# A change to a kernel

A Trainium2 kernel in raw Bass. Each change is traced through the code before it is run; then its result is given, and at the end why.

## The inputs

From the reference program:

~~~python
kernel_name = 'mk_vit_tower_postln_d4_tok_img1024_r4_0de6cd'
~~~

The reference program's inputs, by name, type and shape:

~~~text
x: float32 [32, 3, 96, 96]
L0_tok_W: float32 [256, 768]
L0_tok_b: float32 [256]
L0_tok_cls_token: float32 [1, 1, 256]
L0_tok_pos_embedding: float32 [1, 37, 256]
L0_attn_Wq: float32 [256, 256]
L0_attn_Wk: float32 [256, 256]
L0_attn_Wv: float32 [256, 256]
L0_attn_Wout: float32 [256, 256]
L0_attn_bout: float32 [256]
L0_ffn_Wr: float32 [256, 8]
L0_ffn_Wg: float32 [8, 256, 512]
L0_ffn_Wu: float32 [8, 256, 512]
L0_ffn_Wd: float32 [8, 512, 256]
L1_attn_splat_positions: float32 [64, 256]
L1_attn_splat_log_scales: float32 [64]
L1_attn_splat_amplitudes: float32 [64]
L1_attn_Wv: float32 [256, 256]
L1_attn_Wo: float32 [256, 256]
L1_ffn_w_gate: float32 [16, 256]
L1_ffn_w1_e: float32 [16, 128, 256]
L1_ffn_w3_e: float32 [16, 128, 256]
L1_ffn_w2_e: float32 [16, 256, 128]
L1_ffn_w1_s: float32 [256, 256]
L1_ffn_w3_s: float32 [256, 256]
L1_ffn_w2_s: float32 [256, 256]
L2_attn_Wq: float32 [256, 256]
L2_attn_Wk: float32 [256, 256]
L2_attn_Wv: float32 [256, 256]
L2_attn_Wf1: float32 [256, 32]
L2_attn_Wf2: float32 [32, 512]
L2_attn_Wg1: float32 [256, 32]
L2_attn_Wg2: float32 [32, 256]
L2_attn_Wo: float32 [256, 256]
L2_attn_norm_w: float32 [256]
L2_ffn_w_gate: int32 [768, 256]
L2_ffn_w_up: int32 [768, 256]
L2_ffn_w_down: int32 [256, 768]
L3_attn_Wqkv_w: float32 [768, 256]
L3_attn_Wqkv_b: float32 [768]
L3_attn_conv_w: float32 [256, 256, 3]
L3_attn_conv_b: float32 [256]
L3_attn_out_w: float32 [256, 256]
L3_attn_out_b: float32 [256]
L3_ffn_r1_w: float32 [128, 262]
L3_ffn_r1_b: float32 [128]
L3_ffn_r2_w: float32 [32, 128]
L3_ffn_w_up: float32 [32, 1024, 256]
L3_ffn_w_down: float32 [32, 256, 512]
L3_ffn_a_up: float32 [16, 256, 256]
L3_ffn_a_down: float32 [16, 256, 128]
~~~

## The kernel

This version passes the check below. Parts that the changes do not touch are left out, as marked.

~~~python
from contextlib import ExitStack
import numpy as np
import concourse.bass as bass
from concourse import mybir
F32 = mybir.dt.float32
I32 = mybir.dt.int32
U32 = mybir.dt.uint32
ALU = mybir.AluOpType
ACT = mybir.ActivationFunctionType
AX = mybir.AxisListType.X
P = 128
B = 32
T = 37
SP = 64
D = 256
KD = D // P
NG = 4
GI = B // NG
GN = GI * T
NT = B * T
# ... lines 21 to 31 left out
NJ = sum(b * n for _, b, n, _ in BLOCKS) + T % 2
NR = sum(max(0, min(b, T - c)) for _, b, _, _ in BLOCKS for c in range(b, T, 2 * b)) + T
LN_EPS = 1e-5
CONST = {}
def build_constants():
# ... lines 37 to 54 left out
    both = lambda f: np.stack([valid & f(*x) for x in lefts], 1)
    parts["left"] = both(lambda lv, j, c: (t > j) & (t < c))
    parts["pick_left"] = both(lambda lv, j, c: t == j)
    parts["right"] = np.stack([valid & (t >= c) & (t <= t_) for lv, t_, c in rights], 1)
    parts["pick_right"] = np.stack([valid & (t == t_) for lv, t_, c in rights], 1)
    parts["head_mean"] = (r[:, None] // 32 == r[None, :] // 32) / 32.0
    parts["pair_mask"] = mask
    parts["head_rows"] = r[:, None] // HD == np.arange(8)[None, :]
    parts["pair_rows"] = r[:, None] // SP == np.arange(2 * HD)[None, :] // HD
    parts["not_before"] = -1.0 * (r[:, None] >= r[None, :])
    parts["slot_base"] = np.broadcast_to(SP * np.arange(32), (P, 32))
    parts["tail"] = np.stack([r < B * T % P, -3.0 * (r >= B * T % P)], 1)
    parts["tril4"] = np.broadcast_to((np.arange(4)[None, :] < np.arange(4)[:, None]).reshape(1, 16), (P, 16))
    at = 0
    out = []
    for name, a in parts.items():
        a = np.asarray(a, np.float32)
# ... lines 72 to 74 left out
    return np.ascontiguousarray(np.concatenate(out, 1))
CONSTS = build_constants()
def bcast(ap, at, n):
    dims = list(ap.ap)
    return bass.AP(ap.tensor, ap.offset, dims[:at + 1] + [[0, n]] + dims[at + 1:])
def tower(nc, inp, out, scratch):
    ctx = ExitStack()
    with ctx:
        def sb(name, shape, dt=F32):
            return ctx.enter_context(nc.sbuf_tensor(name, shape, dt))
        def sem(name):
            return ctx.enter_context(nc.semaphore(name))
        hP = sb("hP", [P, KD, B, SP])
        acc = sb("acc", [P, KD, NT])
        xc = sb("xc", [P, KD, NT])
        rs = sb("rs", [P, NT])
        aT = sb("aT", [P, KD, B, CP])
        ring = sb("ring", [P, 2, RING])
        cst = sb("cst", [P, CONSTS.shape[1]])
        wA = sb("wA", [P, WA])
        arena = sb("arena", [P, AR])
        spare = sb("spare", [P, SPARE])
        zcol = sb("zcol", [P, 1])
        epscol = sb("epscol", [P, 1])
        PS = ctx.enter_context(nc.psum_tensor("PS", [P, 8, 512], F32))
# ... lines 100 to 112 left out
        def hpair(k, p):
            return hP[:, k, 2 * p:2 * p + 2, :].rearrange("q a t -> q (a t)")
# ... lines 115 to 120 left out
        pads_zeroed = sem("pads_zeroed")
# ... lines 122 to 141 left out
        def block_before(eng, n):
            eng.wait_ge(h_ready, NG * (n + 1))
        NH = B // 4
        RES_END = {0: NH, 2: NH + NG, 4: NH + 2 * NG, 6: 2 * NH + 2 * NG}
        def ln_pe(layer):
            pe = nc.tensor
            if layer % 2:
                pe.wait_ge(ffn_acc, FFN_END[layer])
            else:
                pe.wait_ge(res_ready, RES_END[layer])
            for g in range(NG):
                for k in range(KD):
                    mm = pe.matmul(PS[:, g, 0:GN], const("mean"), acc[:, k, g * GN:(g + 1) * GN],
                                   start=(k == 0), stop=(k == KD - 1))
                mm.then_inc(mean_ready, 1)
            for g in range(NG):
                pe.wait_ge(sq_ready, NG * layer + g + 1)
                for k in range(KD):
                    mm = pe.matmul(PS[:, NG + g, 0:GN], const("mean"), acc[:, k, g * GN:(g + 1) * GN],
                                   start=(k == 0), stop=(k == KD - 1))
                mm.then_inc(var_ready, 1)
        def ln_dve(layer):
            v = nc.vector
            for g in range(NG):
                n = NG * layer + g + 1
                sl = slice(g * GN, (g + 1) * GN)
                v.wait_ge(mean_ready, n)
                v.tensor_tensor(xc[:, :, sl], acc[:, :, sl], bcast(PS[:, g, 0:GN], 0, KD),
                                ALU.subtract).then_inc(xc_ready, 1)
            for g in range(NG):
                n = NG * layer + g + 1
                sl = slice(g * GN, (g + 1) * GN)
                v.wait_ge(xc_ready, n)
                v.wait_ge(rstd_ready, n)
                for k in range(KD):
                    ins = v.tensor_tensor(hgroup(k, g), compact(xc[:, k, sl]), compact(rs[:, sl]), ALU.mult)
                ins.then_inc(h_ready, 1)
        def ln_act(layer):
            a = nc.scalar
            for g in range(NG):
                n = NG * layer + g + 1
                sl = slice(g * GN, (g + 1) * GN)
                a.wait_ge(xc_ready, n)
                a.activation(acc[:, :, sl], xc[:, :, sl], ACT.Square).then_inc(sq_ready, 1)
            for g in range(NG):
                n = NG * layer + g + 1
                sl = slice(g * GN, (g + 1) * GN)
                a.wait_ge(var_ready, n)
                ins = a.activation(rs[:, sl], PS[:, NG + g, 0:GN], ACT.Ln, bias=epscol[:, 0:1])
            act_then(ins)
            for g in range(NG):
                sl = slice(g * GN, (g + 1) * GN)
                a.activation(rs[:, sl], rs[:, sl], ACT.Exp, scale=-0.5).then_inc(rstd_ready, 1)
        def per(ap, n):
            return bass.AP(ap.tensor, ap.offset, list(ap.ap) + [[0, n]])
        def start_sync():
            nc.sync.dma_start(cst[:, :], inp["consts"]).then_inc(cst_loaded, 16)
        def start_pool():
            pool = nc.gpsimd
            pool.memset(hP[:, :, :, :], 0.0).then_inc(pads_zeroed, 1)
# ... lines 202 to 212 stand in the diff
        tok_side = tw(2 * (T + 2)).rearrange("q (k n) -> q k n", k=2)
        tok_pos = arena[:, 4 * 6 * GT:4 * 6 * GT + 2 * T].rearrange("q (k n) -> q k n", k=2)
        tok_x = arena[:, 0:4 * 6 * GT].rearrange("q (g k n) -> q g k n", g=4, k=6)
        x_loaded = [sem(f"x_loaded{g}") for g in range(NG)]
        tok_ready = sem("tok_ready")
        def tok_sync():
            sp = nc.sync
            sp.dma_start(wA[:, 0:6 * D + 2 * (T + 2)], inp["tok_w"]).then_inc(wA_loaded, 16)
            for g in range(NG):
                sp.dma_start(tok_x[:, g].rearrange("q k n -> q (k n)"), inp["patches"][g]).then_inc(x_loaded[g], 16)
# ... lines 223 to 258 left out
        def project_dve(bias):
            v = nc.vector
            for g in range(NG):
                proj_count["n"] += 1
                v.wait_ge(proj_ready, proj_count["n"])
                for c in range(KD):
                    ins = v.scalar_tensor_tensor(out=compact(acc[:, c, g * GN:(g + 1) * GN]),
# ... lines 266 to 268 left out
        HN = 4 * T
        ma = carve(arena, AR)
        q_s = ma(2 * NT).rearrange("q (c n) -> q c n", c=2)
# ... lines 272 to 311 left out
        CHUNK, CHUNK_BANK, CHUNK_PREV, CHUNK_READ = {}, {}, {}, {}
        for m in range(2):
# ... lines 314 to 323 left out
            for (kind, j), bank in zip(keys, banks):
# ... lines 325 to 327 left out
                CHUNK_BANK[key] = bank
                CHUNK_PREV[key] = last.get(bank)
                last[bank] = key
# ... lines 331 to 334 left out
                else:
                    CHUNK_READ[key] = (heads_read, 1 + sum(s is heads_read for s, _ in CHUNK_READ.values()))
        PROLOGUE_LAST = {4: ("v", 1), 5: ("k", 2), 6: ("q", 2)}
        def await_read(eng, m, kind, j):
            s, n = CHUNK_READ[m, kind, j]
            eng.wait_ge(s, n)
        def await_keys(eng, m, j):
            eng.wait_ge(keys_spread, m * NH + j + 1)
# ... lines 343 to 355 left out
        def attention_pe(m, wq, wk, wv, wo, conv):
# ... lines 357 to 361 left out
            def heads(kind, j, w):
                bank = begin(kind, j)
# ... lines 364 to 368 left out
            def value_rows(j):
                bank = begin("v", j)
# ... lines 371 to 377 left out
            def convolve(j):
                bank = begin("c", j)
# ... lines 380 to 387 left out
            def project(j):
                bank = begin("o", j)
# ... lines 390 to 467 left out
        def attention_act(m, bias):
# ... lines 469 to 472 left out
            def evacuate_turned(n):
# ... lines 474 to 476 left out
                src = PS[:, 4:6, :].rearrange("q b (m i t) -> q (b m) i t", m=4, i=2)
                a.activation(pt_s, src[:, :, :, 0:T], ACT.Copy).then_inc(pt_ready, 1)
            def evacuate_heads(kind, j):
                key = (m, kind, j)
                a.wait_ge(chunk_ready, CHUNK[key] + 1)
                src = PS[:, CHUNK_BANK[key], 0:2 * HN].rearrange("q (c i t) -> q c i t", c=2, i=4)
# ... lines 483 to 489 left out
                if bias is None:
                    a.activation(dst, src, ACT.Identity, bias=zcol[:, 0:1], scale=scale).then_inc(heads_read, 1)
                else:
                    a.activation(dst[:, 0], src[:, 0], ACT.Identity, bias=bias[:, b:b + 1], scale=scale)
                    a.activation(dst[:, 1], src[:, 1], ACT.Identity, bias=bias[:, b + 1:b + 2],
# ... lines 495 to 526 left out
        def attention_dve(m, vbias, obias):
            v = nc.vector
            def shift(n):
                src = PS[:, 2 * (n % 2):2 * (n % 2) + 2, 0:8 * T].rearrange("q b (h j) -> q b h j", h=8)
# ... lines 531 to 535 left out
                if m:
                    dve_then(v.tensor_tensor(dst.rearrange("q (b h) j -> q b h j", b=2), src,
# ... lines 538 to 540 left out
                else:
                    dve_then(v.tensor_reduce(mx.rearrange("q (b h) -> q b h", b=2), src, AX, ALU.max))
                    v.tensor_tensor(dst.rearrange("q (b h) j -> q b h j", b=2), src,
# ... lines 544 to 565 left out
            def residual(j):
                v.wait_ge(chunk_ready, CHUNK[m, "o", j] + 1)
                for c in range(KD):
                    ins = v.scalar_tensor_tensor(out=acc[:, c, j * HN:(j + 1) * HN].rearrange("q (i t) -> q i t", i=4),
# ... lines 570 to 603 left out
        a0_wv = w0(512).rearrange("q (k n) -> q k n", k=2)
        a0_wo = w0(512).rearrange("q (k n) -> q k n", k=2)
        a0_b = w0(2)
        attn0_loaded = sem("attn0_loaded")
        rows_cleared = sem("rows_cleared")
        def block0_loads():
# ... lines 610 to 616 stand in the diff
            block_before(nc.tensor, 0)
            nc.tensor.wait_ge(attn0_loaded, 16)
            attention_pe(0, a0_wq, a0_wk, a0_wv, a0_wo, None)
            ln_pe(0)
        def block0_act():
            block_before(nc.scalar, 0)
            attention_act(0, None)
            ln_act(0)
        def block0_dve():
            block_before(nc.vector, 0)
            nc.vector.wait_ge(attn0_loaded, 16)
            attention_dve(0, None, a0_b)
            ln_dve(0)
# ... lines 630 to 632 left out
        tmp = fa(4 * GN).rearrange("q (s c n) -> q s c n", s=2, c=2)
        cb = fa(2 * NT).rearrange("q (s n) -> q s n", s=2)
        FA = fa.at
        ffn_up = sem("ffn_up")
        ffn_sg = sem("ffn_sg")
        ffn_hid = sem("ffn_hid")
        ffn_down = sem("ffn_down")
        ffn_out = sem("ffn_out")
        ffn_acc = sem("ffn_acc")
        ring_full = [sem(f"ring_full{i}") for i in range(2)]
# ... lines 643 to 648 stand in the diff
            FFN_STEP[n], FFN_OG[n], FFN_RING[n], FFN_CB[n] = count
            count[0] += e * NG * u
            count[1] += e * NG
            count[2] += e // 2 if w else 0
            count[3] += e // 2 if w else 0
            FFN_END[n] = count[1]
# ... lines 655 to 657 left out
        def ffn_loop(eng, n, body):
            body(0, True)
            if FFN[n][0] > 2:
                with eng.Fori(1, FFN[n][0] // 2) as i:
                    body(i, False)
        def ffn_sync(n, wait_combine):
            sp = nc.sync
            E, U, w, r = FFN[n]
# ... lines 666 to 690 stand in the diff
            S = len(order)
            def body(i, first):
                base = FFN_STEP[n] + i * S
                ogs = FFN_OG[n] + i * 2 * NG
                def out_product(x, step, ogs):
                    s, g, u = order[x]
                    pe.wait_ge(ffn_hid, step + 1)
                    if u == 0 and not (isinstance(ogs, int) and ogs + s * NG + g < 2):
                        pe.wait_ge(ffn_out, ogs + s * NG + g - 1)
                    for c in range(KD):
                        at = u * UNIT + 4 * P + c * P
                        mm = pe.matmul(PS[:, 4 + 2 * (g % 2) + c, 0:GN], ring[:, s, at:at + P], hact[:, x % 2, :],
                                       start=(u == 0), stop=(u == U - 1))
                    mm.then_inc(ffn_down, 1)
                for x, (s, g, u) in enumerate(order):
                    step = base + x
                    if g == 0 and u == 0:
                        if weights_ready:
                            weights_ready(pe)
                        else:
                            pe.wait_ge(ring_full[s], 16 * (FFN_RING[n] + i + 1))
                    if not (isinstance(step, int) and step < 2):
                        pe.wait_ge(ffn_hid, step - 1)
                    for b in range(2):
                        for k in range(KD):
                            at = u * UNIT + (2 * b + k) * P
                            mm = pe.matmul(PS[:, 2 * (x % 2) + b, 0:GN], ring[:, s, at:at + P], hgroup(k, g),
                                           start=(k == 0), stop=(k == KD - 1))
                    mm.then_inc(ffn_up, 1)
                    if x:
# ... lines 721 to 726 stand in the diff
            body.last()
        def ffn_act(n):
            a = nc.scalar
            order = ffn_order(n)
            def body(i, first):
                for x in range(len(order)):
                    step = FFN_STEP[n] + i * len(order) + x
                    a.wait_ge(ffn_up, step + 1)
                    if not (isinstance(step, int) and step < 2):
                        a.wait_ge(ffn_hid, step - 1)
                    a.activation(sg[:, x % 2, :], PS[:, 2 * (x % 2), 0:GN], ACT.Silu).then_inc(ffn_sg, 1)
            ffn_loop(a, n, body)
        def ffn_begin_dve():
            v = nc.vector
# ... lines 741 to 747 stand in the diff
            S = len(order)
            v.wait_ge(acc_begun, (n + 1) // 2)
            def body(i, first):
                def hidden(x):
                    step = FFN_STEP[n] + i * S + x
                    v.wait_ge(ffn_sg, step + 1)
                    if not (isinstance(step, int) and step < 2):
                        v.wait_ge(ffn_down, step - 1)
                    v.tensor_tensor(hact[:, x % 2, :], sg[:, x % 2, :], PS[:, 2 * (x % 2) + 1, 0:GN],
                                    ALU.mult).then_inc(ffn_hid, 1)
                def add_output(s, g, i, peeled):
                    og = FFN_OG[n] + i * 2 * NG + s * NG + g
                    sl = slice(g * GN, (g + 1) * GN)
                    v.wait_ge(ffn_down, FFN_STEP[n] + i * S + (s * NG + g + 1) * U)
                    if not (isinstance(og, int) and og < 2):
                        v.wait_ge(ffn_acc, og - 1)
                    src = PS[:, 4 + 2 * (g % 2):6 + 2 * (g % 2), 0:GN]
                    if r is None:
                        if s:
                            v.wait_ge(ffn_acc, og - 3)
                        v.tensor_tensor(tmp[:, g % 2], src, acc[:, :, sl], ALU.add).then_inc(ffn_out, 1)
# ... lines 769 to 790 stand in the diff
            steps["dve"] += 1
# ... lines 792 to 806 stand in the diff
        gate_loaded = sem("gate_loaded")
        gate_ready = sem("gate_ready")
        gate_shifted = sem("gate_shifted")
        gate_exp = sem("gate_exp")
        comb_ready = sem("comb_ready")
        combT_ready = sem("combT_ready")
        combT_copied = sem("combT_copied")
        comb_stored = sem("comb_stored")
        ga = carve(arena, AR)
        ga(FA)
        g_lg, g_gt, g_eq, g_pre, g_sel, g_rst, g_e, g_c = [ga(256) for _ in range(8)]
        g_m8 = ga(128).rearrange("q (a b) -> q a b", b=8)
        g_room, g_sum, g_rec = ga(64), ga(64), ga(64)
# ... lines 820 to 830 stand in the diff
            pe = nc.tensor
            pe.wait_ge(comb_ready, c + 1)
            for p in range(NP):
                mm = pe.transpose(PS[0:E, p // 4, (p % 4) * P:(p % 4 + 1) * P], tile3(g_c, E)[:, p, :], ident)
            mm.then_inc(combT_ready, 1)
        def combine_dve(c, E):
            v = nc.vector
            v.wait_ge(combT_ready, c + 1)
            src = PS[0:E, 0:4, :].rearrange("q b (a t) -> q (b a) t", t=SP)[:, :, 0:T]
            v.tensor_copy(g_T[0:E].rearrange("q (a t) -> q a t", t=T), src).then_inc(combT_copied, 1)
        def combine_sync(c, E):
            nc.sync.wait_ge(combT_copied, c + 1)
            nc.sync.dma_start(scratch[c, 0:E, :], g_T[0:E]).then_inc(comb_stored, 16)
            nc.sync.wait_ge(comb_stored, 16 * (c + 1))
        g0_w = gate_w[:, 0:16].rearrange("q (k e) -> q k e", k=2)
        g1_w = gate_w[:, 16:48].rearrange("q (k e) -> q k e", k=2)
        def block1_sync():
            nc.sync.dma_start(gate_w[:, :], inp["gates"]).then_inc(gate_loaded, 16)
            ffn_sync(1, lambda sp: combine_sync(0, 8))
        def block1_pe():
            block_before(nc.tensor, 1)
            nc.tensor.wait_ge(gate_loaded, 16)
            logits_pe(g0_w, 8)
            combine_pe(0, 8)
            nc.tensor.wait_ge(combT_copied, 1)
            ffn_pe(1)
            ln_pe(1)
        def block1_act():
            a = nc.scalar
            block_before(a, 1)
            a.wait_ge(gate_shifted, 1)
            a.activation(tile3(g_e, 8), tile3(g_e, 8), ACT.Exp).then_inc(gate_exp, 1)
            ffn_act(1)
            ln_act(1)
        def block1_dve():
            v = nc.vector
            block_before(v, 1)
            ffn_begin_dve()
            v.wait_ge(gate_ready, 1)
            lg, gt, eq, pre, sel, rst, e, c = [tile3(x, 8) for x in (g_lg, g_gt, g_eq, g_pre, g_sel, g_rst, g_e, g_c)]
            dve_then(v.tensor_copy(lg, PS[:, 0, 0:128].rearrange("q (a b) -> q a b", b=8)))
            choose_dve(lg, 16, 8, 2, sel, (g_m8, gt, eq, pre, g_room[:, 0:16]), rst)
            v.tensor_tensor(e, lg, per(g_m8[:, :, 0], 8), ALU.subtract).then_inc(gate_shifted, 1)
            v.wait_ge(gate_exp, 1)
            dve_then(v.tensor_tensor(c, e, sel, ALU.mult))
# ... lines 876 to 879 left out
            ffn_dve(1)
            ln_dve(1)
# ... lines 882 to 889 left out
        sp_sq = s2(2 * NT).rearrange("q (k n) -> q k n", k=2)
        sp_raw = s2(NT)
# ... lines 892 to 918 left out
        def block2_pe():
            pe = nc.tensor
            block_before(pe, 2)
# ... lines 922 to 931 left out
            for p in range(NP):
                if p >= 4:
                    pe.wait_ge(sp_v_evac, p - 3)
                for k in range(KD):
                    mm = pe.matmul(PS[:, 4 + p % 4, 0:D], hpair(k, p), sp_wv[:, k, :], start=(k == 0), stop=(k == 1))
# ... lines 937 to 976 left out
        def block2_act():
            a = nc.scalar
            block_before(a, 2)
# ... lines 980 to 985 left out
            for g in range(NG):
                a.wait_ge(sp_d2_ready, g + 1)
                sl = slice(g * GN, (g + 1) * GN)
                a.activation(sp_raw[0:S2, sl], sp_raw[0:S2, sl], ACT.Exp, scale=sp_col[0:S2, 3:4]).then_inc(sp_exp_ready, 1)
# ... lines 990 to 995 left out
        def block2_dve():
            v = nc.vector
            block_before(v, 2)
# ... lines 999 to 1036 left out
                if p >= 2:
                    v.wait_ge(sp_u_ready, p - 1)
                v.tensor_copy(sp_cb[0:S2, p % 2], per(sp_c[0:S2, 2 * p:2 * p + 2], P)).then_inc(sp_c_ready, 1)
                if p >= 2:
                    out_rows_of(p - 2)
            out_rows_of(NP - 2)
# ... lines 1043 to 1076 stand in the diff
            s4 = g_e.rearrange("q (a b) -> q a b", b=4)
            t1, gs = g_gt[:, 0:64], g_room
            dve_then(v.tensor_tensor(gs, s4[:, :, 0], s4[:, :, 1], ALU.add))
# ... lines 1080 to 1108 stand in the diff
        gs_w1 = w4(2 * M).rearrange("q (k n) -> q k n", k=2)
        gs_nw = w4(2)
        gs_wo = w4(2 * D).rearrange("q (k n) -> q k n", k=2)
        gs_w2 = w4(H8 * M)
        gs_RT = w4(2 * 4 * NR).rearrange("q (i c n) -> q i c n", i=2, c=4)
        gs_R = w4(2 * 4 * NR).rearrange("q (c i n) -> q c i n", i=2, c=4)
# ... lines 1115 to 1119 left out
        gs_q, gs_k = [s4_(2 * NT).rearrange("q (p c i t) -> q p c i t", p=NP, c=2, i=2) for _ in range(2)]
        gs_v = s4_(NP * D).rearrange("q (p n) -> q p n", p=NP)
        gs_lf, gs_s = [s4_(8 * 512).rearrange("q (x n) -> q x n", x=8) for _ in range(2)]
        gs_L = s4_(4 * 512).rearrange("q (s i n) -> q s i n", s=2, i=2)
        gs_qv = s4_(512)
        gs_A = carve(acc[:, :, :].rearrange("q k n -> q (k n)"), KD * NT)(16 * NR).rearrange(
            "q (i b c t) -> q i b c t", i=2, b=4, c=2)
        gs_qx = carve(rs, NT)(2 * 2 * 2 * NR).rearrange("q (s x n) -> q s x n", s=2, x=4)
# ... lines 1128 to 1131 left out
        gs_neg, gs_sum, gs_rec = [sx(8) for _ in range(3)]
        gs_ox = ring[:, 0, 3 * UNIT:3 * UNIT + 4 * NR].rearrange("q (x n) -> q x n", x=4)
        gs_out = ring[:, 1, 3 * UNIT:3 * UNIT + 4 * T].rearrange("q (x t) -> q x t", x=4)
        gs_rms = arena[:, 0:2 * NT].rearrange("q (c n) -> q c n", c=2)
        gs_sq = arena[:, 2 * NT:4 * NT].rearrange("q (c n) -> q c n", c=2)
# ... lines 1137 to 1166 left out
        def half(i):
            return slice(i * SP, (i + 1) * SP)
        def pair_f(x):
            return gs_t12[0:DK, 2 * x:2 * x + 2, :].rearrange("q a t -> q (a t)")
        def block4_pe():
            pe = nc.tensor
            block_before(pe, 4)
            pe.wait_ge(wA_loaded, 48 + 32)
            n = 0
            for g in range(NG):
# ... lines 1177 to 1192 left out
                for p in range(4 * g, 4 * g + 4):
                    if p >= 4:
                        pe.wait_ge(gs_v_evac, p - 3)
                    for k in range(KD):
                        mm = pe.matmul(PS[:, 4 + p % 4, 0:D], hpair(k, p), gs_wv[:, k, :], start=(k == 0),
# ... lines 1198 to 1210 left out
            def left_decays(n):
                pe.wait_ge(gs_lf_ready, n // 4 + 1)
                pe.wait_ge(gs_a, 2 * n)
                for i in range(2):
                    pe.matmul(PS[0:NJ, 4 + i, :], const("left")[half(i)], gs_lf[half(i), n % 8, :], start=True,
                              stop=True).then_inc(gs_zl, 1)
            def slot_rows(n):
                pe.wait_ge(gs_s_ready, n // 4 + 1)
                pe.wait_ge(gs_r, 2 * n)
                for i in range(2):
                    pe.matmul(PS[0:NJ, 2 + i, :], const("pick_left")[half(i)], gs_s[half(i), n % 8, :], start=True,
# ... lines 1222 to 1234 left out
            def right_decays(n):
                if n:
                    pe.wait_ge(gs_lt, 2 * n)
                for c in range(4):
                    for i in range(2):
                        mm = pe.matmul(PS[:, 6 + i, c * NR:(c + 1) * NR], gs_lf[half(i), n % 8, c * P:(c + 1) * P],
                                       const("right")[half(i)], start=True, stop=True, skip_group_check=True)
                        if c == 3:
                            mm.then_inc(gs_zr, 1)
            def slots(p):
# ... lines 1245 to 1249 left out
                for i in range(2):
                    for h in range(H8):
                        e = h % 2
                        mm = pe.matmul(PS[half(e), 2 + i, (h // 2) * NR:(h // 2 + 1) * NR],
# ... lines 1254 to 1351 left out
        def block4_act():
# ... lines 1353 to 1355 left out
            def log_forget(x):
# ... lines 1357 to 1359 left out
                bank = (5 + x) % 4 if x < 4 else 1
# ... lines 1361 to 1388 left out
            for g in range(NG):
                for c in range(KD):
                    x = 2 * g + c
                    a.wait_ge(gs_zg, x + 1)
                    a.activation(agroup(c, g), compact(PS[:, 2 + x % 2, 0:GN]), ACT.Sigmoid).then_inc(gs_gated, 1)
# ... lines 1394 to 1447 left out
            for g in range(NG):
                a.wait_ge(gs_aT, 4 * g + 4)
                sl = slice(g * GN, (g + 1) * GN)
# ... lines 1451 to 1453 left out
            for g in range(NG):
                a.wait_ge(gs_means, g + 1)
                sl = slice(g * GN, (g + 1) * GN)
                ins = a.activation(gs_rms[:, :, sl], PS[:, 2 * g:2 * g + 2, 0:GN], ACT.Ln, bias=epscol[:, 0:1])
            act_then(ins)
            for g in range(NG):
                sl = slice(g * GN, (g + 1) * GN)
                a.activation(gs_rms[:, :, sl], gs_rms[:, :, sl], ACT.Exp, scale=-0.5).then_inc(gs_rstd, 1)
# ... lines 1462 to 1554 left out
        def block4_dve():
# ... lines 1556 to 1558 left out
            def log_forget(x):
# ... lines 1560 to 1562 left out
                bank = (5 + x) % 4 if x < 4 else 1
                v.tensor_scalar(gs_s[:, x % 8, :], PS[:, bank, :], 0.0, None, ALU.min).then_inc(gs_min, 1)
# ... lines 1565 to 1592 left out
            def pairs(q):
                if q:
                    v.wait_ge(gs_o2, q)
                for i in range(2):
                    v.wait_ge(gs_b, 2 * q + i + 1)
                    src = PS[0:NJ, 4 * i:4 * i + 2, 0:4 * NR].rearrange("q b (h t) -> q b h t", h=4)
                    v.tensor_tensor(gs_B[0:NJ, i], src, bcast(bcast(const("pair_mask")[0:NJ, :], 0, 4), 0, 2),
                                    ALU.mult).then_inc(gs_bm, 1)
            def masked(n):
                v.wait_ge(gs_at, 4 * n + 4)
                v.wait_ge(gs_slots, 2 * n)
                for i in range(2):
                    src = PS[0:NJ, 4:8, 2 * i * NR:2 * (i + 1) * NR].rearrange("q b (c t) -> q b c t", c=2)
# ... lines 1606 to 1639 left out
            for g in range(NG):
                v.wait_ge(gs_rstd, g + 1)
                sl = slice(g * GN, (g + 1) * GN)
# ... lines 1643 to 1651 left out
        def block5_sync():
            nc.sync.wait_ge(ffn_down, FFN_STEP[5])
# ... lines 1654 to 1660 left out
        def block5_pe():
            block_before(nc.tensor, 5)
            ffn_pe(5, lambda pe: pe.wait_ge(dequantized, 2))
# ... lines 1664 to 1709 left out
        NTL = len(TILES)
# ... lines 1711 to 1786 left out
        def block7_sync():
            sp = nc.sync
            sp.wait_ge(h_ready, NG * 6)
            sp.dma_start(wA[:, r7_at:r7_end], inp["router"]).then_inc(gate_loaded, 16)
            for dst, row in ((r1m, 0), (r1z, 5)):
                sp.dma_start(dst, inp["router_stats"][row:row + 1, :].broadcast_to([P, P])).then_inc(gate_loaded, 16)
            sp.dma_start(r1s[0:5, :], inp["router_stats"][0:5, :]).then_inc(gate_loaded, 16)
            def expert_up(x, e):
                src = inp["experts"][bass.ds(e, 1)].rearrange("a q n -> q (a n)")
                sp.dma_start(ex_w[x][:, 0:UPW], src[:, 0:UPW]).then_inc(ex_full[x], 16)
            def expert_down(x, e):
                src = inp["experts"][bass.ds(e, 1)].rearrange("a q n -> q (a n)")
                sp.dma_start(ex_w[x][:, UPW:RING], src[:, UPW:RING]).then_inc(ex_down_full[x], 16)
            def adapter(y, K):
                src = inp["ffn3"][bass.ds(K, 1)].rearrange("a q n -> q (a n)")
                sp.dma_start(ad_w[:, y, :], src).then_inc(ad_full[y], 16)
            sp.wait_ge(ffn_down, FFN_STEPS)
# ... lines 1804 to 1808 left out
            sp.wait_ge(res_ready, RES_END[6])
# ... lines 1810 to 1812 left out
            sp.wait_ge(rows_scattered, 16 * 2 * NTL)
            src = inp["rows"].rearrange("(j q) d -> q j d", q=P)
            for x in range(4):
                sp.dma_start(xg[:, 4 * x:4 * x + 4], src[:, 4 * x:4 * x + 4]).then_inc(xg_loaded[x], 16)
            def pair_up(y, K):
                sp.wait_ge(ex_up, K - 1)
                for b in range(2):
                    expert_up(2 * y + b, 2 * K + b)
            def pair_down(y, K):
                sp.wait_ge(ex_down, 2 * K - 2)
# ... lines 1823 to 1826 left out
            def store_rows(y, J):
                sp.wait_ge(ex_out, J + 1)
                sp.dma_start(inp["yrows"][bass.ds(J * P, P), :], ye[:, y, :]).then_inc(ye_stored[y], 16)
# ... lines 1830 to 1841 left out
            for h, tiles in enumerate(HALVES):
                sp.wait_ge(router_dve, ROUTER["out%d" % h])
                full = [i for i, n in tiles if n == P]
                rws = out_rows[full[0] * P:(full[-1] + 1) * P, :].rearrange("(i q) d -> q i d", q=P)
                sp.dma_start(rws, X[:, full[0]:full[-1] + 1]).then_inc(all_stored, 16)
                for i, n in tiles:
                    if n < P:
                        sp.dma_start(out_rows[i * P:i * P + n, :], X[0:n, i, :]).then_inc(all_stored, 16)
            sp.wait_ge(all_stored, 16 * 3)
        def flat(banks, n):
            return [(b, min(512, n - 512 * j)) for j, b in enumerate(banks)]
        def block7_pe():
# ... lines 1854 to 1865 left out
            for g in range(NG):
                sl = slice(g * GN, (g + 1) * GN)
# ... lines 1868 to 1876 left out
            for g in range(NG):
                sl = slice(g * GN, (g + 1) * GN)
                pe.matmul(PS[:, 4 + g, 0:GN], r1s[0:5, :], statT[0:5, sl], start=False, stop=True).then_inc(r_h1p, 1)
# ... lines 1880 to 1953 left out
            def body(i, first):
                for y in range(2):
                    J = 2 * i + y
# ... lines 1957 to 1969 left out
        def block7_act():
# ... lines 1971 to 1992 left out
            def body(i, first):
                for y in range(2):
                    J = 2 * i + y
# ... lines 1996 to 2012 left out
        def block7_pool():
# ... lines 2014 to 2022 left out
            def body(i, first):
                for y in range(2):
                    J = 2 * i + y
                    if not first:
                        po.wait_ge(ad_up, J - 1)
                    src = xe[:, bass.ds(po.snap(J * D) if not first else J * D, D)]
                    po.tensor_copy(ex_x[:, y].rearrange("q k n -> q (k n)"), src).then_inc(ex_x_ready, 1)
# ... lines 2030 to 2041 left out
        def block7_dve():
# ... lines 2043 to 2086 left out
            pr, score, weight, sel, gt, eq, pre, rst, t8, kept, slot, rank = small
# ... lines 2088 to 2105 left out
            S = lambda x: x[0:E7]
# ... lines 2107 to 2123 left out
            before = [PS[:, 5 + j, 0:NTL * E7].rearrange("q (e i) -> q e i", i=NTL) for j in range(2)]
            dve_then(v.tensor_scalar(room7, PS[:, 7, 0:E7], -1.0, float(CAP), ALU.mult, ALU.add))
            v.tensor_tensor(turned(pre), before[1], per(room7, NTL), ALU.is_lt)
            dve_then(v.tensor_tensor(turned(slot), before[1], per(room7, NTL), ALU.min))
            v.tensor_tensor(eq, eq, pre, ALU.mult)
            dve_then(v.tensor_tensor(turned(slot), turned(slot), before[0], ALU.add))
            v.tensor_tensor(slot, slot, bcast(const("slot_base"), 0, NTL), ALU.add)
            dve_then(v.tensor_tensor(turned(kept), turned(eq), marks[:, 0], ALU.add))
            flat2 = lambda x: x.rearrange("q i e -> q (i e)")
            dve_then(v.tensor_tensor_scan(flat2(rank), flat2(rst), flat2(kept), 0.0, ALU.mult, ALU.add))
            v.tensor_reduce(c7[:, 0, :], kept, AX, ALU.add)
            dve_then(v.tensor_tensor(rank, rank, kept, ALU.mult))
            for k in range(2):
                v.scalar_tensor_tensor(out=gt, in0=rank, scalar=k + 1.0, in1=slot, op0=ALU.is_equal, op1=ALU.mult)
                dve_then(v.scalar_tensor_tensor(out=t8, in0=rank, scalar=k + 1.0, in1=weight, op0=ALU.is_equal,
                                                op1=ALU.mult))
                v.tensor_reduce(c7[:, 1 + k, :], gt, AX, ALU.add)
# ... lines 2141 to 2147 left out
            def evacuate(y, J):
                v.wait_ge(ex_down, 2 * J + 2)
                if not isinstance(J, int):
# ... lines 2151 to 2154 left out
            def body(i, first):
                for y in range(2):
                    J = 2 * i + y
                    v.wait_ge(ex_sg_ready, J + 1)
                    if not first:
# ... lines 2160 to 2162 left out
                    if not first:
# ... lines 2164 to 2167 left out
                    if y or not first:
# ... lines 2169 to 2197 left out
        def _(sp):
# ... lines 2199 to 2209 left out
        def _(pool):
# ... lines 2211 to 2217 left out
        def _(pe):
# ... lines 2219 to 2229 left out
        def _(act):
# ... lines 2231 to 2240 left out
        def _(dve):
# ... lines 2242 to 2251 left out
def rows(w):
    k = w.shape[0] // P
    return w.reshape(k, P, w.shape[1]).transpose(1, 0, 2).reshape(P, -1)
def columns(b):
    return b.reshape(-1, P).T
def units(wg, wu, wd):
    e, _, f = wg.shape
    u = f // P
    g = wg.reshape(e, KD, P, u, P).transpose(0, 2, 3, 1, 4).reshape(e, P, u, KD * P)
    p = wu.reshape(e, KD, P, u, P).transpose(0, 2, 3, 1, 4).reshape(e, P, u, KD * P)
    d = wd.reshape(e, u, P, D).transpose(0, 2, 1, 3)
    return np.concatenate([g, p, d], 3).reshape(e, P, u * UNIT)
def lay_out(i):
    t = lambda w: np.swapaxes(w, -1, -2)
    a = {"consts": CONSTS}
    x = i["x"].reshape(NG, GI, 3, 6, 16, 6, 16).transpose(0, 2, 4, 6, 1, 3, 5).reshape(NG, 6, P, -1)
    a["patches"] = x.transpose(0, 2, 1, 3).reshape(NG, P, -1)
    side = np.concatenate([i["L0_tok_pos_embedding"][0], i["L0_tok_b"][None], i["L0_tok_cls_token"][0]])
    a["tok_w"] = np.concatenate([rows(t(i["L0_tok_W"])), rows(t(side))], 1)
    a["attn0"] = np.concatenate([rows(t(i["L0_attn_Wq"])), rows(t(i["L0_attn_Wk"])), rows(t(i["L0_attn_Wv"])), rows(t(i["L0_attn_Wout"])), columns(i["L0_attn_bout"])], 1)
    a["gates"] = np.concatenate([rows(i["L0_ffn_Wr"]), rows(t(i["L1_ffn_w_gate"]))], 1)
    a["ffn0"] = units(i["L0_ffn_Wg"], i["L0_ffn_Wu"], i["L0_ffn_Wd"])
    a["splat"] = np.concatenate([rows(t(i["L1_attn_splat_positions"])), rows(i["L1_attn_Wv"]), rows(i["L1_attn_Wo"])], 1)
# ... lines 2275 to 2283 stand in the diff
    a["slots_2"] = np.concatenate([i["L2_attn_Wf2"], np.pad(i["L2_attn_Wg2"], ((0, 0), (0, D)))], 0)
    a["ffn2"] = units(t(i["L2_ffn_w_gate"])[None], t(i["L2_ffn_w_up"])[None], t(i["L2_ffn_w_down"])[None])[0]
    w, b = i["L3_attn_Wqkv_w"], i["L3_attn_Wqkv_b"]
    conv = i["L3_attn_conv_w"]
    a["attn3"] = np.concatenate(
# ... lines 2289 to 2292 left out
    up = t(i["L3_ffn_w_up"]).reshape(32, KD, P, 1024).transpose(0, 2, 1, 3).reshape(32, P, -1)
    down = t(i["L3_ffn_w_down"]).reshape(32, 4, P, D).transpose(0, 2, 1, 3).reshape(32, P, -1)
    a["experts"] = np.concatenate([up, down], 2)
    r1 = t(i["L3_ffn_r1_w"])
    a["router"] = np.concatenate([rows(r1[0:D]), t(i["L3_ffn_r2_w"]), i["L3_ffn_r1_b"][:, None]], 1)
    a["router_stats"] = r1[D:]
    gate, upper = np.split(t(i["L3_ffn_a_up"]), 2, axis=-1)
    a["ffn3"] = units(gate, upper, t(i["L3_ffn_a_down"]))
    return {k: np.ascontiguousarray(v) for k, v in a.items()}
def kernel(**inputs):
    import concourse.bacc as bacc
    from concourse.bass_utils import run_bass_kernel_spmd
    arrays = {f"in_{k}": v for k, v in lay_out({k: np.asarray(v) for k, v in inputs.items()}).items()}
    nc = bacc.Bacc("TRN2", target_bir_lowering=False, num_devices=1)
    inp = {k[3:]: nc.dram_tensor(k, v.shape, mybir.dt.from_np(v.dtype), kind="ExternalInput").ap()
           for k, v in arrays.items()}
    out = nc.dram_tensor("out", (B, T, D), F32, kind="ExternalOutput").ap()
    scratch = nc.dram_tensor("scratch", (3, 32, NT), F32, kind="Internal").ap()
    for name in ("rows", "yrows"):
        inp[name] = nc.dram_tensor(name, (16 * P, D), F32, kind="Internal").ap()
    tower(nc, inp, out, scratch)
    r = run_bass_kernel_spmd(nc, [arrays], core_ids=[0])
    return r.results[0]["out"]
~~~

## The check

Each version is built for the chip and then run in the instruction-level simulator with its race detector on. The run must end, and the outputs must be finite and agree with the reference within bounds. A version can fail by a data race, a semaphore race, a deadlock, NaN or inf, wrong values, a read of memory that it has not written, or a refusal by the build. The simulator fills memory that was never written with NaN and refuses most reads of bytes that still belong to an earlier tile. The race detector takes semaphore waits and drains, with what follows from them, as order. Queue order serves between TensorE's matmuls and transposes, except in the row-tile case below; on another engine it does not order a compute instruction's write after an earlier compute instruction's read, whatever the distance. It also counts as data races, when nothing orders them, two engines on one PSUM bank and 32-partition quadrant, reads included; two matmuls from different row tiles of one tiling mode into one bank and quadrant; and two Pool instructions in which different Q7 cores both read or both write the same 16 partitions, the cores being counted from each operand's start partition. A wait on an engine's compute instruction covers its earlier compute instructions. Most reads of SBUF or PSUM bytes last written under another tensor's name are refused, padding included.

## Change 1, to the kernel above

~~~diff
--- before.py
+++ after.py
@@ -202,11 +202,10 @@
             pool.memset(aT[:, :, :, :], 0.0).then_inc(pads_zeroed, 1)
             pool.memset(zcol[:, :], 0.0).then_inc(pads_zeroed, 1)
             pool.memset(epscol[:, :], LN_EPS).then_inc(pads_zeroed, 1)
-            pool.memset(one_rows[:, :], 1.0).then_inc(pads_zeroed, 1)
             attention_pads_pool()
         def start_engine(eng):
             eng.wait_ge(cst_loaded, 16)
-            eng.wait_ge(pads_zeroed, 5)
+            eng.wait_ge(pads_zeroed, 4)
         GT = GI * (T - 1)
         tw = carve(wA, WA)
         tok_w = tw(6 * D).rearrange("q (k n) -> q k n", k=6)
@@ -610,7 +609,7 @@
             clear = aT[:, :, :, :].rearrange("q k a t -> q (k a t)")[:, 0:8 * D]
             cleared = inp["rows"].rearrange("(x q y) d -> x q (y d)", x=2, q=P)
             nc.sync.dma_start(wA[:, tw.at:w0.at], inp["attn0"]).then_inc(attn0_loaded, 16)
-            nc.sync.wait_ge(pads_zeroed, 5)
+            nc.sync.wait_ge(pads_zeroed, 4)
             for x in range(2):
                 nc.sync.dma_start(cleared[x], clear).then_inc(rows_cleared, 16)
         def block0_pe():
@@ -643,6 +642,7 @@
         cb_full = [sem(f"cb_full{i}") for i in range(2)]
         acc_begun = sem("acc_begun")
         FFN = {1: (8, 4, "ffn0", 0), 3: (18, 1, "ffn1", 1), 5: (2, 3, None, None)}
+        SHARED = {3: 2}
         FFN_STEP, FFN_OG, FFN_RING, FFN_CB, FFN_END = {}, {}, {}, {}, {}
         count = [0, 0, 0, 0]
         for n, (e, u, w, r) in FFN.items():
@@ -666,25 +666,30 @@
             S = 2 * NG * U
             def weights(i, s):
                 if n > 1 or not isinstance(i, int):
-                    before = FFN_STEP[n] if isinstance(i, int) else FFN_STEP[n] + i * S - S + (s + 1) * NG * U
+                    before = FFN_STEP[n] if isinstance(i, int) and i == 0 else FFN_STEP[n] + i * S - S + (s + 1) * NG * U
                     sp.wait_ge(ffn_down, before)
                 src = inp[w][bass.ds(2 * i + s, 1)].rearrange("a q n -> q (a n)")
                 sp.dma_start(ring[:, s, 0:U * UNIT], src).then_inc(ring_full[s], 16)
             def combine(i, s):
-                if not isinstance(i, int):
+                if not isinstance(i, int) or i:
                     sp.wait_ge(ffn_out, FFN_OG[n] + i * 2 * NG - 2 * NG + (s + 1) * NG)
-                row = scratch[r, bass.ds(2 * i + s, 1), :]
+                row = scratch[r, bass.ds(2 * i + s - SHARED.get(n, 0), 1), :]
                 sp.dma_start(cb[:, s, :], row.broadcast_to([P, NT])).then_inc(cb_full[s], 16)
             for s in range(2):
                 weights(0, s)
+            begun = 1
+            if n in SHARED:
+                begun = 2
+                for s in range(2):
+                    weights(1, s)
             wait_combine(sp)
             for s in range(2):
-                combine(0, s)
-            with sp.Fori(1, E // 2) as i:
+                combine(begun - 1, s)
+            with sp.Fori(begun, E // 2) as i:
                 for s in range(2):
                     weights(i, s)
                     combine(i, s)
-        def ffn_pe(n, weights_ready=None):
+        def ffn_pe(n, weights_ready=None, first_steps_done=None):
             pe = nc.tensor
             U = FFN[n][1]
             order = ffn_order(n)
@@ -721,6 +726,9 @@
                         out_product(x - 1, step - 1, ogs)
                     elif not first:
                         out_product(S - 1, step - 1, ogs - 2 * NG)
+                if first and first_steps_done:
+                    pe.wait_ge(ffn_hid, base + S)
+                    first_steps_done()
                 body.last = lambda: out_product(S - 1, FFN_STEP[n] + FFN[n][0] // 2 * S - 1,
                                                 FFN_END[n] - 2 * NG)
             ffn_loop(pe, n, body)
@@ -741,7 +749,7 @@
             for k in range(KD):
                 ins = v.tensor_copy(acc[:, k, :].rearrange("q (a t) -> q a t", t=T), hP[:, k, :, 0:T])
             ins.then_inc(acc_begun, 1)
-        def ffn_dve(n):
+        def ffn_dve(n, beside=iter(())):
             v = nc.vector
             E, U, w, r = FFN[n]
             order = ffn_order(n)
@@ -769,22 +777,38 @@
                         v.wait_ge(ffn_out, og + 1)
                         v.tensor_copy(acc[:, :, sl], tmp[:, g % 2]).then_inc(ffn_acc, 1)
                         return
+                    if n in SHARED and peeled:
+                        if s and g == 0:
+                            v.wait_ge(cb_full[s], 16 * (FFN_CB[n] + 1))
+                        v.tensor_tensor(acc[:, :, sl], acc[:, :, sl], src, ALU.add).then_inc(ffn_out, 1)
+                        v.wait_ge(ffn_out, og + 1)
+                        v.memset(tmp[:, g % 2, 0, 0:1], 0.0).then_inc(ffn_acc, 1)
+                        return
                     if g == 0:
                         v.wait_ge(cb_full[s], 16 * (FFN_CB[n] + i + 1))
                     v.tensor_tensor(tmp[:, g % 2], src, bcast(cb[:, s, sl], 0, KD), ALU.mult).then_inc(ffn_out, 1)
                     v.wait_ge(ffn_out, og + 1)
                     v.tensor_tensor(acc[:, :, sl], acc[:, :, sl], tmp[:, g % 2], ALU.add).then_inc(ffn_acc, 1)
                 for x, (s, g, u) in enumerate(order):
+                    if first and x < 6:
+                        next(beside, None)
                     hidden(x)
+                    if first and x < 6:
+                        next(beside, None)
                     if u == 0:
                         if x:
                             add_output(*order[x - 1][:2], i, first)
                         elif not first:
                             add_output(1, NG - 1, i - 1, False)
+                for _ in beside:
+                    pass
                 body.last = lambda: add_output(1, NG - 1, E // 2 - 1, False)
             ffn_loop(v, n, body)
             body.last()
-        def choose_dve(vals, R, E, k, sel, work, reset, before=None):
+        def choose_dve(*operands):
+            for _ in choose_steps_dve(*operands):
+                pass
+        def choose_steps_dve(vals, R, E, k, sel, work, reset):
             v = nc.vector
             m8, gt, eq, pre, room = work
             v.memset(reset, 1.0).then_inc(dve_step, 1)
@@ -792,15 +816,19 @@
             for i in range(R):
                 ins = v.max(m8[:, i, :], vals[:, i, :])
             dve_then(ins)
+            yield
             dve_then(v.memset(reset[:, :, 0:1], 0.0))
             thr = per(m8[:, :, k - 1], E)
             v.tensor_tensor(eq, vals, thr, ALU.is_equal)
             dve_then(v.tensor_tensor(gt, vals, thr, ALU.is_gt))
+            yield
             v.tensor_tensor_scan(pre.rearrange("q a b -> q (a b)"), reset.rearrange("q a b -> q (a b)"),
                                  eq.rearrange("q a b -> q (a b)"), 0.0, ALU.mult, ALU.add)
             dve_then(v.tensor_reduce(room, gt, AX, ALU.add))
+            yield
             dve_then(v.tensor_scalar(room, room, -1.0, float(k), ALU.mult, ALU.add))
             dve_then(v.tensor_tensor(pre, pre, per(room, E), ALU.is_le))
+            yield
             dve_then(v.tensor_tensor(eq, eq, pre, ALU.mult))
             dve_then(v.tensor_tensor(sel, gt, eq, ALU.add))
         gate_w = sb("gate_w", [P, 48])
@@ -820,11 +848,11 @@
         g_T = ga(NT)
         def tile3(ap, E):
             return ap[:, 0:16 * E].rearrange("q (a b) -> q a b", b=E)
-        def logits_pe(w, E):
+        def logits_pe(w, E, bank=0):
             pe = nc.tensor
             for p in range(NP):
                 for k in range(KD):
-                    mm = pe.matmul(PS[:, 0, p * E:(p + 1) * E], hpair(k, p), w[:, k, :], start=(k == 0),
+                    mm = pe.matmul(PS[:, bank, p * E:(p + 1) * E], hpair(k, p), w[:, k, :], start=(k == 0),
                                    stop=(k == KD - 1))
             mm.then_inc(gate_ready, 1)
         def combine_pe(c, E):
@@ -1043,34 +1071,37 @@
             out_rows_of(NP - 1)
             project_dve([zcol[:, 0:1]] * 2)
             ln_dve(2)
-        one_rows = sb("one_rows", [2, NT])
-        one_stored = sem("one_stored")
         def block3_pool():
-            nc.gpsimd.wait_ge(pads_zeroed, 5)
-            nc.gpsimd.dma_start(scratch[1, 16:18, :], one_rows[:, :]).then_inc(one_stored, 16)
+            block_before(nc.gpsimd, 3)
+            for s in range(2):
+                nc.gpsimd.memset(cb[:, s, :], 1.0).then_inc(cb_full[s], 16)
         def block3_sync():
-            def combined(sp):
-                combine_sync(1, 16)
-                sp.wait_ge(one_stored, 16)
-            ffn_sync(3, combined)
+            ffn_sync(3, lambda sp: combine_sync(1, 16))
         def block3_pe():
-            block_before(nc.tensor, 3)
-            logits_pe(g1_w, 16)
-            combine_pe(1, 16)
-            nc.tensor.wait_ge(combT_copied, 2)
-            ffn_pe(3)
+            pe = nc.tensor
+            block_before(pe, 3)
+            logits_pe(g1_w, 16, 7)
+            pe.wait_ge(gate_exp, 2)
+            def turn_combine():
+                combine_pe(1, 16)
+                pe.wait_ge(combT_copied, 2)
+            ffn_pe(3, first_steps_done=turn_combine)
             ln_pe(3)
         def block3_act():
             a = nc.scalar
             block_before(a, 3)
             a.wait_ge(gate_ready, 2)
-            a.activation(g_e, PS[:, 0, 0:256], ACT.Sigmoid).then_inc(gate_exp, 1)
+            a.activation(g_e, PS[:, 7, 0:256], ACT.Sigmoid).then_inc(gate_exp, 1)
             ffn_act(3)
             ln_act(3)
         def block3_dve():
             v = nc.vector
             block_before(v, 3)
             ffn_begin_dve()
+            ffn_dve(3, gate3_dve())
+            ln_dve(3)
+        def gate3_dve():
+            v = nc.vector
             v.wait_ge(gate_exp, 2)
             E = 16
             sc, gt, eq, pre, sel, rst, c, mk = [tile3(x, E) for x in (g_e, g_gt, g_eq, g_pre, g_sel, g_rst, g_c, g_lg)]
@@ -1080,29 +1111,36 @@
             for x, y in ((0, 2), (0, 3), (1, 2), (1, 3), (2, 3)):
                 dve_then(v.tensor_tensor(t1, s4[:, :, x], s4[:, :, y], ALU.add))
                 dve_then(v.tensor_tensor(gs, gs, t1, ALU.max))
+                if x == 1:
+                    yield
+            yield
             g3 = gs.rearrange("q (p g) -> q p g", g=4)
             other = bass.AP(g3.tensor, g3.offset, [g3.ap[0], g3.ap[1], [0, 4], g3.ap[2]])
             own = per(g3, 4)
             cmp4 = lambda x: x[:, 0:256].rearrange("q (p g o) -> q p g o", g=4, o=4)
             v.tensor_tensor(cmp4(g_eq), other, own, ALU.is_equal)
             dve_then(v.tensor_tensor(cmp4(g_pre), other, own, ALU.is_gt))
+            yield
             dve_then(v.tensor_tensor(tile3(g_eq, 16), tile3(g_eq, 16), bcast(const("tril4"), 0, 16), ALU.mult))
             dve_then(v.tensor_tensor(g_pre, g_pre, g_eq, ALU.add))
+            yield
             dve_then(v.tensor_reduce(g_sum, g_pre.rearrange("q (a b) -> q a b", b=4), AX, ALU.add))
             dve_then(v.tensor_scalar(g_sum, g_sum, 2.0, None, ALU.is_lt))
             dve_then(v.tensor_scalar(g_rec, g_sum, 2.0, -2.0, ALU.mult, ALU.add))
             m4 = g_lg.rearrange("q (a b) -> q a b", b=4)
+            yield
             dve_then(v.tensor_tensor(m4, s4, per(g_sum, 4), ALU.mult))
             dve_then(v.tensor_tensor(m4, m4, per(g_rec, 4), ALU.add))
-            choose_dve(mk, 16, E, 4, sel, (g_m8, gt, eq, pre, g_room[:, 0:16]), rst)
+            yield
+            yield from choose_steps_dve(mk, 16, E, 4, sel, (g_m8, gt, eq, pre, g_room[:, 0:16]), rst)
             dve_then(v.tensor_tensor(c, sc, sel, ALU.mult))
             dve_then(v.tensor_reduce(g_sum[:, 0:16], c, AX, ALU.add))
+            yield
             dve_then(v.tensor_scalar(g_sum[:, 0:16], g_sum[:, 0:16], 1e-6, None, ALU.add))
             dve_then(v.reciprocal(g_rec[:, 0:16], g_sum[:, 0:16]))
             v.tensor_tensor(c, c, per(g_rec[:, 0:16], E), ALU.mult).then_inc(comb_ready, 1)
+            yield
             combine_dve(1, 16)
-            ffn_dve(3)
-            ln_dve(3)
         H8, M, DK = 8, 64, 32
         w4 = carve(wA, WA)
         gs_wq, gs_wk, gs_wv = [w4(2 * D).rearrange("q (k n) -> q k n", k=2) for _ in range(3)]
@@ -2275,9 +2313,9 @@
     a["splat_side"] = np.concatenate([i["L1_attn_splat_positions"], i["L1_attn_splat_log_scales"][:, None],
                                       i["L1_attn_splat_amplitudes"][:, None]], 1)
     half = lambda w: t(w).reshape(D, 2, P).transpose(1, 0, 2)
-    a["ffn1"] = units(np.concatenate([t(i["L1_ffn_w1_e"]), half(i["L1_ffn_w1_s"])]),
-                      np.concatenate([t(i["L1_ffn_w3_e"]), half(i["L1_ffn_w3_s"])]),
-                      np.concatenate([t(i["L1_ffn_w2_e"]), t(i["L1_ffn_w2_s"]).reshape(2, P, D)]))
+    a["ffn1"] = units(np.concatenate([half(i["L1_ffn_w1_s"]), t(i["L1_ffn_w1_e"])]),
+                      np.concatenate([half(i["L1_ffn_w3_s"]), t(i["L1_ffn_w3_e"])]),
+                      np.concatenate([t(i["L1_ffn_w2_s"]).reshape(2, P, D), t(i["L1_ffn_w2_e"])]))
     a["slots"] = np.concatenate([rows(i["L2_attn_Wq"]), rows(i["L2_attn_Wk"]), rows(i["L2_attn_Wv"]),
                                  rows(np.concatenate([i["L2_attn_Wf1"], i["L2_attn_Wg1"]], 1)),
                                  columns(i["L2_attn_norm_w"]), rows(i["L2_attn_Wo"])], 1)
~~~

### Trace

1. Hunks in order.
 - Pool drops the `one_rows` memset; waits on `pads_zeroed` go from 5 to 4.
 - `SHARED = {3: 2}` is added.
 - `ffn_sync` preloads pair 1 before `wait_combine`, shifts scratch rows by 2 and starts its loop at `begun`.
 - `ffn_pe` gains a callback after the first body.
 - `ffn_dve` interleaves a generator `beside` and gains a peeled branch (acc, tmp, ffn_out, ffn_acc, cb_full).
 - The body of `choose_dve` becomes a generator, `choose_steps_dve`, which `choose_dve` runs through.
 - `logits_pe` takes a bank, and block 3 uses bank 7.
 - `block3_pool` memsets `cb` to 1.0, adding 16 to each `cb_full`.
 - Block 3's gate becomes `gate3_dve`.
 - `ffn1` weights put the two shared experts first.

2. `pads_zeroed`. The printed increments are hP, aT, zcol and epscol, which is 4 once `one_rows` goes. Both printed waits say 4. The insides of `attention_pads_pool` are left out, but the old total of 5 matched these four plus `one_rows`. `one_stored` and its wait leave together, and so does the write of scratch rows 16:18. Rows now read run from 2*1+0-2=0 to 2*8+1-2=15, all stored by `combine_sync`.

3. Weights and rows. `np.concatenate([half(...), t(...)])` gives (2+16, D, 128), and w2 has its two shared blocks first. Expert index 2i+s: 0 and 1 are shared, and 2..17 pair with scratch rows 0..15. Consistent.

4. Does sync block on something PE cannot reach? For n=3, S=8. `weights(1,0)` waits ffn_down >= STEP+4 and `weights(1,1)` waits STEP+8. In the first body PE issues products 0..6. Product 7 comes in the second body at x=0, after `first_steps_done`. That callback needs `combT_copied` 2, which needs DVE but nothing from sync. The second body then needs ring_full[0] at RING+2, which `weights(1,0)` gives after STEP+4. Product 7 then waits ffn_out OG+6, and the first body yields 7 outputs (og 0..6). So STEP+8 arrives, `weights(1,1)` goes out, and x=4 finds it. No cycle here.

5. Can DVE sit in `combine_dve` before `hidden(7)`? PE waits `ffn_hid, base + S` before the transposes, so reaching `combine_dve` early would hang. `beside` is advanced twice for each x<6: 12 calls. Yields: two at x==1 in the group loop, one after it (3), after is_gt (4), after the g_pre add (5), before m4 (6), after m4 (7), four in `choose_steps_dve` (11), after the g_sum reduce (12), after comb_ready (13). The twelfth call stops at yield 12; `comb_ready` and `combine_dve` run in `for _ in beside: pass`, after all eight hiddens. It fits with no call to spare. In the Fori body the generator is exhausted and emits nothing.

6. The first next() waits gate_exp 2 before `hidden(0)`. PE issues logits, ACT issues the sigmoid, and neither needs DVE beyond h_ready. Each yield follows a `dve_then` or the signalled comb_ready write, so no intermediate is left unfenced across a split.

7. PSUM. Bank 7 was last read by ACT in ln(2); h_ready 16 follows rstd, which follows it. Logits write bank 7, the sigmoid reads it, and PE waits gate_exp 2 before any product with g=1 writes bank 7. The transposes fill banks 0..3. Before them `pe.wait_ge(ffn_hid, base + S)` covers DVE's reads of banks 1 and 3, and hidden(7) waits ffn_sg STEP+8, which covers ACT's reads of banks 0 and 2. After them PE waits combT_copied 2 before up-step 8. ACT's next read waits ffn_up STEP+9. No two engines overlap there.

8. Peeled add. og=OG: `acc += src` reads one PSUM and one SBUF input, legal on VectorE. `v.wait_ge(ffn_out, og + 1)` fences it before the dummy memset of tmp raises ffn_acc. og+4 rereads the same acc columns; og's ffn_out wait already passed. The first read of acc is after the acc_begun wait.

9. The last shared output, og 7, is not handled as peeled. The second body calls `add_output(1, NG - 1, i - 1, False)`, which multiplies src by cb[:,1, g=3 columns]. What value lies there? Pool's memset wrote 1.0. DVE waited `cb_full[1]` at 16*(CB+1) at s=1,g=0, og 4, before og 7. The product is unscaled, which is right for a shared expert. Sync must not overwrite cb[:,1] first: `combine(1,1)` waits ffn_out OG+8-8+8=OG+8, exactly og 7's multiply. That multiply needs only up-step 8 and product 7, both reachable by step 4.

10. cb[:,0]: DVE never waits for Pool's first memset directly. Is the DMA of `combine(1,0)` ordered after it? Sync passed ffn_down STEP+8, whose product waited ffn_out OG+6; og 5's output follows DVE's cb_full[1] wait, and a wait on Pool's second memset covers the first. The write pair is ordered, and so are the two increments of cb_full[0]. The wait 16*(CB+2) then needs both.

11. Pool's memset against older users of the arena: it waits h_ready 16, after block 2's engines finished through ln(2). FFN 1's cb reads are older still. cb_full at that point is 16*4 for each slot, all waited by DVE. Counts in FFN 3: one Pool plus 8 DMA (i=1..8), making 9 = FFN_CB step e//2.

12. Loop middle, i=2: weights(2,0) waits STEP+12; combine(2,0) waits OG+12; og 8..11 use cb_full[0] at CB+2, already issued. Last, i=8: rows 14 and 15, wait CB+9. `body.last` for og 71 reads cb[:,1] from row 15. Correct.

13. FFN 1: begun=1 and combine(0,s) has no wait and no shift, unchanged. `iter(())` yields nothing. FFN 5 still uses the r None branch.

14. Operand rule: `memset(...).then_inc(cb_full[s], 16)` is a compute instruction adding 16. The Trainium skill's quick reference (Trainium Kernel Development and Optimization) says DMA semaphores step by 16 and compute ones by 1. Whether the builder enforces this for a Pool instruction is not stated. This stays as the one open risk. The position of `block3_pool` in the Pool program is left out.

15. Weighing: the deadlock count (step 5), the unpeeled og 7 (step 9) and the cb overwrite all close. The riskiest new access is og 7's read of cb[:,1], closed by `v.wait_ge(cb_full[s], 16 * (FFN_CB[n] + 1))` before it and sync's ffn_out OG+8 wait after it. The forecast is a pass, with a build refusal over the increment of 16 as the remaining doubt.

Verdict before the run: it passes the check (chance of passing: 85 in 100).

### Result

The version passed the check. It also gave the right result on a Trainium2 chip.

## Why change 1 passed

A near version failed with a data race:

~~~text
RaceCondition: Single-core race (core 0)
READ(arena) without proper synchronization with prior op WRITE(arena) which is Pool instruction #12, but this READ is only synchronized with Pool instructions through #10.
Prior Instruction I-360 :  PL Memset out=[dt.float32@arena_set+3552:[[19600, 128], [1, 1184]]] mode=Const constant=1065353216  update:S[cb_full1]+=16
Current Instruction I-11139 : DVE TensorTensor wait:S[ffn_acc]>=R[DVE_tmp_11136] out=[dt.float32@arena_set+1776:[[19600, 128], [1, 592]]] in=[dt.float32@PS_set+3072:[[4096, 128], [512, 2], [1, 296]], dt.float32@arena_set+4440:[[19600, 128], [0, 2], [1, 296]]] op=AluOpType.mult  update:S[ffn_out]++1
~~~

From that version to this one:

~~~diff
--- before.py
+++ after.py
@@ -672,5 +672,5 @@
                 sp.dma_start(ring[:, s, 0:U * UNIT], src).then_inc(ring_full[s], 16)
             def combine(i, s):
-                if not isinstance(i, int):
+                if not isinstance(i, int) or i:
                     sp.wait_ge(ffn_out, FFN_OG[n] + i * 2 * NG - 2 * NG + (s + 1) * NG)
                 row = scratch[r, bass.ds(2 * i + s - SHARED.get(n, 0), 1), :]
@@ -779,4 +779,6 @@
                         return
                     if n in SHARED and peeled:
+                        if s and g == 0:
+                            v.wait_ge(cb_full[s], 16 * (FFN_CB[n] + 1))
                         v.tensor_tensor(acc[:, :, sl], acc[:, :, sl], src, ALU.add).then_inc(ffn_out, 1)
                         v.wait_ge(ffn_out, og + 1)
~~~

The place most easily broken is the last shared output, og 7. It is not taken by the `peeled` branch: the second body calls `add_output(1, NG - 1, i - 1, False)`, which multiplies by `cb[:, 1]`, columns g=3. That slot must hold Pool's 1.0.

In this version DVE waits `v.wait_ge(cb_full[s], 16 * (FFN_CB[n] + 1))` at s=1, g=0 (og 4), so og 7 follows the memset. The near version has no such wait. Its message names exactly this pair: the Pool Memset at `arena_set+3552` (cb[:, 1]) and the DVE multiply reading `arena_set+4440`, which is 3552 + 3*296. The printed wait there is only on `ffn_acc`, and its Pool order reaches #10 while the memset is #12. The rule is the check's: only semaphore waits and drains, with what follows from them, order two engines.

The other differing line, `if not isinstance(i, int) or i:`, makes `combine(1, 1)` wait for ffn_out OG+8, og 7's own multiply, before its DMA replaces the ones. Without it nothing printed holds that DMA behind the read. That second hazard is likely, but not run alone, as the message does not name it. The changed `SHARED` path needs both lines.

The trace in hindsight. The forecast was right. Step 9 decided it: og 7 reads through the unpeeled path, ordered after the memset, which is the near version's pair, and before the DMA. Step 10 rightly adds the order of the two writes to `cb[:, 0]`.

Step 5 is false in "It fits with no call to spare". `gate3_dve` has 13 yields and 12 calls are made. A thirteenth would stop after `comb_ready`, still before `combine_dve`, and only a fourteenth would block ahead of `hidden(7)`. One call is to spare, and the conclusion stands.

Step 2 leaned on the old total of 5 for the unseen `attention_pads_pool`. Step 11 rested on unprinted parts of block 2 for the arena's older users. The result settles both for this check. It also settles step 14: Pool's increment of 16 builds and runs, the near message printing `update:S[cb_full1]+=16`.

To carry over. When a peeled first pass skips the wait on a buffer but its last item is finished in the next loop body, check that this item's read is ordered after the buffer's fill and before its next DMA refill.
